# A change to a kernel

A Trainium2 kernel in raw Bass. Each change is traced through the code before it is run; then its result is given, and at the end why.

## The inputs

The reference program's inputs, by name, type and shape:

~~~text
x: float32 [2048, 128]
adj: float32 [2048, 2048]
L0_gnn_W_proj: float32 [128, 128]
L0_gnn_b_proj: float32 [128]
L0_gnn_W_gcn: float32 [128, 128]
L0_gnn_b_gcn: float32 [128]
L0_ffn_Wg: float32 [128, 8]
L0_ffn_bg: float32 [8]
L0_ffn_bias: float32 [8]
L0_ffn_W1: float32 [8, 128, 256]
L0_ffn_b1: float32 [8, 256]
L0_ffn_W2: float32 [8, 256, 128]
L0_ffn_b2: float32 [8, 128]
L1_gnn_w: float32 [128, 128]
L1_ffn_ln1_w: float32 [128]
L1_ffn_ln2_w: float32 [128]
L1_ffn_wq: float32 [128, 128]
L1_ffn_wk: float32 [64, 128]
L1_ffn_wv: float32 [64, 128]
L1_ffn_wo: float32 [128, 128]
L1_ffn_router_w: float32 [8, 128]
L1_ffn_w1: float32 [8, 341, 128]
L1_ffn_w2: float32 [8, 128, 341]
L1_ffn_w3: float32 [8, 341, 128]
~~~

## The kernel

This version passes the check below. Parts that the changes do not touch are left out, as marked.

~~~python
from contextlib import ExitStack
import concourse.bass as bass
from concourse import mybir
F32 = mybir.dt.float32
F16 = mybir.dt.float16
BF16 = mybir.dt.bfloat16
I32 = mybir.dt.int32
ALU = mybir.AluOpType
ACT = mybir.ActivationFunctionType
AX_X = mybir.AxisListType.X
P = 128
T = 2048
D = 128
NT = T // P
CW = 512
NC = T // CW
# ... lines 17 to 25 left out
E1 = 8
H1 = 341
# ... lines 28 to 30 left out
EARLY = GTS[0] + GTS[1]
FIRST = (2 * EARLY * P - E1 * (P - 1) + P - 1) // P
SLOTS = (2 * T + E1 * (P - 1)) // P
IDS = ((0, FIRST), (FIRST, SLOTS))
OPEN_END = 2 * EARLY + E1
# ... lines 36 to 42 stand in the diff
HD = 32
SX = 32.0
SW = 256.0
SH = 8.0
SQ = 8.0
class Chain:
# ... lines 49 to 55 left out
    def turn(self, i, per):
# ... lines 57 to 60 left out
    def turn_ends(self, per):
        assert self.here == per, (self.here, per)
# ... lines 63 to 66 left out
def program(nc, x_in, adj_t, adj_in, w_proj, b_proj, w_gcn, b_gcn, f0_wg, f0_bg, f0_bias, f0_w1, f0_b1,
            f0_w2, f0_b2, g1_w, ln1, ln2, wq, wk, wv, wo, w_router, f1_w1, f1_w2, f1_w3, cos_t, sin_t, out):
    with ExitStack() as ctx:
# ... lines 70 to 73 left out
        A = sb("A", [P, NT, T])
        x = sb("x", [P, NT, D])
        xn = sb("xn", [P, NT, D])
        G = sb("G", [P, NT, D])
# ... lines 78 to 87 left out
        wg16 = sb("wg16", [P, 2, 8], F16)
# ... lines 89 to 100 left out
        factor = sb("factor", [P, 4])
# ... lines 102 to 145 left out
        watt = R[:, o:o + 456].bitcast(F16).rearrange("p (s n) -> p s n", s=2)
        WQ, WQR, WK, WKR, WV, WR = 0, 128, 256, 320, 384, 448
        o += 456
        A16 = A[:, :, :].bitcast(F16)
        KQ = 3 * HD
        def slot(c, j, n=1):
            return A[:, j:j + n, CW * c:CW * c + CW]
        def half(c, j, k):
            return A16[:, j, 2 * CW * c + CW * k:2 * CW * c + CW * k + CW]
# ... lines 155 to 158 left out
        def values(t, kv):
            o = CW * (t // TPC) + NKV * HD * (t % TPC) + HD * kv
            return A[:, 3, o:o + HD]
        def q16(c, part):
            return half(c, 4, part)
        def k16(c, part):
            return half(c, 5, part)[0:NKV * HD]
        rope = slot(0, 6, 6)
        yT = A[:, 0, :].rearrange("p (c t) -> p c t", c=NC)
        o_sb = [A[:, 1, CW * c:CW * c + CW] for c in range(NC)]
        d_sb = [A[:, j, CW * c:CW * c + CW] for c, j in ((1, 14), (1, 15), (0, 14), (3, 15))]
        squares = A[:, 14, 0:CW].rearrange("p (t d) -> p t d", t=TPC)
        Pb = slot(3, 6, 8).rearrange("p (b h) t -> p b h t", b=2)
        THREE_FROM = 3 * TPC
        def probabilities(n, pair):
            b = n % 2 if n < THREE_FROM else n % 3
            if b == 2:
                return A[:, 4 + pair, 0:2 * CW].rearrange("p (h t) -> p h t", h=2)
# ... lines 177 to 181 left out
        pm = A[:, 15, o:o + NH * TPC * NC].rearrange("p (h q b) -> p h q b", h=NH, q=TPC)
        o += NH * TPC * NC
        m32 = A[:, 15, o:o + 16].rearrange("p (h q) -> p h q", h=NH)
        o = 4 * T + 848
        ident_b = R[:, o:o + 64].bitcast(BF16)
        ident_h = R[:, o + 64:o + 128].bitcast(F16)
# ... lines 188 to 200 stand in the diff
        def row_of(which, t):
            return (second_rows if which else first_rows)[:, t, :]
        G_flat = G[:, :, :].rearrange("p t d -> p (t d)")
# ... lines 204 to 213 stand in the diff
        def loaded_target(n):
            return slot_rows(n)[:, D + 1:D + 2].bitcast(I32)
        silu_sb = [A[:, 6 + n, 3 * CW:3 * CW + 3 * P] for n in range(2)]
        g32 = [A[:, 8 + n, 3 * CW:3 * CW + 3 * P] for n in range(2)]
        g16 = [A16[:, 10 + n // 2, 6 * CW + CW * (n % 2):6 * CW + CW * (n % 2) + 3 * P] for n in range(6)]
        x16 = [A16[:, 13, 6 * CW + P * n:6 * CW + P * n + P] for n in range(4)]
        def slot_out(n):
            return A[:, n // 16, P * (n % 16):P * (n % 16) + P]
        def pair_rows(c):
            return A[:, 14 + c // 2, 2 * CW * (c % 2):2 * CW * (c % 2) + 2 * CW]
        def free_cols(c, a, n):
            return A[:, 3, CW * c + CW // 2 + a:CW * c + CW // 2 + a + n]
# ... lines 226 to 233 left out
        many, pos_i = [v.bitcast(F16) for v in many], [v.bitcast(I32) for v in pos_i]
# ... lines 235 to 238 left out
        ids_of = lambda v: [v[:, a:b] for a, b in IDS]
        expert_f, expert_i = ids_of(table(1, 152, SLOTS)), ids_of(table(1, 192, SLOTS).bitcast(I32))
        block_f, block_i = ids_of(table(0, 0, SLOTS)), ids_of(table(0, 40, SLOTS).bitcast(I32))
        o = 4 * T + 848 + 512
        lower_h, ones_h = R[:, o:o + 64].bitcast(F16), R[:, o + 64:o + 128].bitcast(F16)
        upto = R[:, o + 128:o + 192].rearrange("p (a b) -> p a b", b=E1)
        slot_no = R[0:1, o + 192:o + 192 + SLOTS]
        sevens = R[0:1, o + 232:o + 232 + SLOTS - FIRST].bitcast(I32)
        filled, touched = R[0:1, o + 256:o + 256 + EARLY], R[0:1, o + 272:o + 272 + NT]
        expert_no, region = R[:, o + 288:o + 296], R[:, o + 296:o + 304]
        scratch = A[0:1, 14, 2 * CW + H1 + 1:2 * CW + H1 + 1 + (SLOTS - FIRST) * 3 * E1]
        empty_rows = xn[:, :, :].rearrange("p t d -> p (t d)")[:, 0:EMPTY_ROWS * RW].rearrange("p (b w) -> p b w", w=RW)
        spare, target = R[:, o + 304:o + 304 + SLOTS].bitcast(I32), R[:, o + 344:o + 344 + SLOTS].bitcast(I32)
        assert o + 384 <= 5 * T
        xT16 = xT[:, :].bitcast(F16)
        xT16 = xT[:, :].bitcast(F16)
        lg1 = R[:, 2 * NT * RW:2 * NT * RW + 10 * NT * 8].rearrange("p (n t e) -> p n t e", n=10, e=8)
# ... lines 256 to 262 stand in the diff
        s_small = sem("small_loaded")
        s_A = [sem(f"adj_tile_{j}_loaded") for j in range(NT)]
        s_const = sem("constants_made")
# ... lines 266 to 301 left out
        s_ld0 = [sem(f"expert0_weights_slot{i}") for i in range(2)]
# ... lines 303 to 344 left out
        s_klo = sem("key_low_ready")
# ... lines 346 to 357 left out
        s_pv = sem("probabilities_used")
# ... lines 359 to 366 left out
        s_route = sem("router_steps")
        s_re = sem("router_exp_ready")
        s_whi = sem("expert1_weights_high")
        s_wlo = sem("expert1_weights_low")
        s_h1 = sem("gate_unit_product")
        s_h3 = sem("up_unit_product")
# ... lines 373 to 378 left out
        s_sT = sem("slot_rows_transposed")
        s_sxh = sem("slot_rows_high")
        s_sxl = sem("slot_rows_low")
        s_yc = sem("slot_output_copied")
# ... lines 383 to 395 stand in the diff
        def last_step(c, j):
            return j == (TPC * c - 1 if c else 0)
        def max_units(c):
# ... lines 399 to 403 left out
        before = {(0, 0): [("w", 3)],
                  (0, 1): [("v", 2), ("qa", 2), ("qb", 2), ("qsum", 2)],
                  (0, 2): [("qlow", 2), ("ka", 2), ("kb", 2), ("ksum", 2)],
                  (0, 3): [("klow", 2)],
                  (1, 0): [("qa", 3), ("qb", 3), ("qsum", 3)],
                  (1, 1): [("qlow", 3), ("ka", 3), ("kb", 3), ("ksum", 3)],
# ... lines 410 to 430 left out
        for c in range(NC):
# ... lines 432 to 435 left out
            for turn, step in enumerate(own):
                units = todo[(turn - late) * per_step:(turn + 1 - late) * per_step] if turn >= late else []
                if turn == len(own) - 1 and todo:
                    units = neg_units(c + 1)
                units = before.get((c, turn), []) + units + behind.get((c, turn), []) + chain_units.get((c, turn), [])
# ... lines 441 to 452 left out
        for c in range(NC):
            mine = [n for n, step in enumerate(steps) if step[0] == c]
            pool_steps += mine[:-DIRECT[c]] if c < NC - 1 else []
        sum_no = {n: 2 * k for k, n in enumerate(pool_steps)}
# ... lines 457 to 459 left out
        summed = [sum(2 for n in pool_steps if steps[n][0] <= c) for c in range(NC)]
# ... lines 461 to 463 left out
        ROUTE_BASE = (0, 28, 74, 120)
        EXPERTS_KNOWN = (ROUTE_BASE[1] + 37, ROUTE_BASE[2] + 42)
        BLOCKS_KNOWN = (ROUTE_BASE[1] + 41, ROUTE_BASE[3])
        X_BANK, GATE_BANK, UP_BANK, Y_BANK = 6, 0, 2, 4
# ... lines 468 to 481 stand in the diff
        first = [(wmat[:, 0, :], w_proj), (wmat[:, 1, :], w_gcn), (cols[:, 0:1], b_proj)]
        small = [
            (wmat[:, 2, :], g1_w), (cols[:, 1:2], b_gcn), (cols[:, 2:3], ln1), (cols[:, 3:4], ln2),
# ... lines 485 to 487 left out
        def many_entries(eng):
            eng.wait_ge(s_flag, 1)
            return eng.If(eng.value_load(flag[0:1, 0:1], min_val=0, max_val=1) > 0)
        def pick(chain, dve, n, L, lg):
# ... lines 492 to 496 left out
            chain(dve.tensor_tensor(key, eq, rev[:, :, :], ALU.mult))
            chain(dve.reduce_max(km, key, AX_X))
# ... lines 499 to 504 stand in the diff
            chain(eng.tensor_tensor(lg[:, 6], lg[:, 3], bc(w1), ALU.mult))
            chain(eng.tensor_tensor(lg[:, 7], lg[:, 4], bc(w2), ALU.mult))
            return eng.tensor_tensor(comb[:, :, :], lg[:, 6], lg[:, 7], ALU.add)
        @block.sync
        def _(sp):
            for g in range(NC):
                w = slice(TPC * g, TPC * g + TPC)
                sp.dma_start(x[:, w, :], x_in[:, w, :]).then_inc(s_x[g], 16)
# ... lines 513 to 523 left out
            for j in range(NT):
                sp.dma_start(A[:, j, :], adj_t[j]).then_inc(s_A[j], 16)
                for i in ROWS_BEHIND.get(j, ()):
                    load_rows(i)
            def load_expert0(s, e):
                sp.dma_start(st_w1[:, s, :], f0_w1[bass.ds(e, 1), :, :].rearrange("a p h -> (a p) h")).then_inc(s_ld0[s], 16)
                sp.dma_start(st_w2[:, s, :, :], f0_w2[bass.ds(e, 1), :, :, :].rearrange("a p k d -> (a p) k d")).then_inc(s_ld0[s], 16)
                sp.dma_start(st_b1[:, s, :], f0_b1[bass.ds(e, 1), :, :].rearrange("a p k -> (a p) k")).then_inc(s_ld0[s], 16)
            with many_entries(sp):
                sp.dma_start(a_row, adj_in[0]).then_inc(g_load, 16)
                with sp.Fori(1, NT) as i:
                    sp.wait_ge(g_sq, i)
                    sp.dma_start(a_row, adj_in[bass.ds(i, 1), :, :].rearrange("a p t -> (a p) t")).then_inc(g_load, 16)
# ... lines 537 to 554 left out
            sp.wait_ge(s_add0, E0 * NC + 2)
            for dst, src in ((cos_sb, cos_t), (sin_sb, sin_t)):
                for h in range(NH):
# ... lines 558 to 566 stand in the diff
                             ).then_inc(s_ld1[s], 16)
            def stack(c, of_queries):
                done, src, dst, heads, order = ((s_qlo, q16, queries, NH, (0, 1, 0)) if of_queries else
                                                (s_klo, k16, keys, NKV, (0, 0, 1)))
                sp.wait_ge(done, c + 1)
                for n, part in enumerate(order):
                    for h in range(heads):
                        sp.dma_start(dst(c, h)[HD * n:HD * n + HD], src(c, part)[HD * h:HD * h + HD]).then_inc(s_stack[c], 16)
            def stack_row_max(c):
                sp.wait_ge(s_negT, c + 1)
                for j in range(NH // 2):
# ... lines 578 to 621 stand in the diff
                o = ENDS[b] - BATCHES[b]
# ... lines 623 to 637 stand in the diff
                             src.rearrange("(t p n) d -> p t (n d)", t=TPC, n=2)).then_inc(s_pair[0], 16)
            def load_pairs_of_tile(q):
                t = TPC * (NC - 1) + q
                sp.dma_start(pair_rows(NC - 1)[:, 2 * D * q:2 * D * q + 2 * D],
                             slots_out[2 * P * t:2 * P * (t + 1), :].rearrange("(p n) d -> p (n d)", n=2)).then_inc(s_pair[1 + q], 16)
            def store(c):
                sp.wait_ge(s_fin, c + 1)
                sp.dma_start(out[:, TPC * c:TPC * c + TPC, :], x[:, TPC * c:TPC * c + TPC, :]).then_inc(s_out, 16)
            def store_tile(q):
# ... lines 647 to 664 stand in the diff
            for c in range(NC - 1):
                store(c)
            sp.wait_ge(s_scat[1], 16 * (SLOTS - OPEN_END))
# ... lines 668 to 673 left out
        def _(pool):
# ... lines 675 to 677 left out
            for n, v in enumerate((SW, 1.0, SH)):
                pool.memset(factor[:, n:n + 1], v)
# ... lines 680 to 699 left out
            def times(out, v, n):
                f = factor[:, n:n + 1]
# ... lines 702 to 704 left out
            def split_expert0(s, count, free):
                pool.wait_ge(s_ld0[s], 48 * count)
                times(st_w1[:, s], st_w1[:, s], 0)
                chain(times(flat0(st_w2, s), flat0(st_w2, s), 0))
# ... lines 709 to 713 left out
                pool.tensor_tensor(w1l[:, s], st_w1[:, s], w1h[:, s], ALU.subtract).then_inc(s_w1s, 1)
                chain(times(flat0(w2h, s), flat0(st_w2, s), 1))
                pool.tensor_tensor(w2l[:, s], st_w2[:, s], w2h[:, s], ALU.subtract).then_inc(s_w2, 1)
# ... lines 717 to 756 left out
            pool.iota(slot_no, pattern=[[1, SLOTS]], base=0, **whole)
            pool.iota(spare, pattern=[[P, SLOTS]], base=2 * T, channel_multiplier=1)
            pool.iota(sevens, pattern=[[0, SLOTS - FIRST]], base=E1 - 1, channel_multiplier=0).then_inc(s_made, 1)
            def rows_root(g):
# ... lines 761 to 767 left out
                pool.tensor_tensor(rd[:, w], rd[:, w], rstd[:, w], ALU.mult).then_inc(s_rstd, 1)
                pool.wait_ge(s_rstd, 3 * NC + g + 1)
                for kv in range(NKV):
# ... lines 771 to 781 stand in the diff
                for pair in range(2):
                    last = pool.memset(head_sums(c, pair), 0.0)
                last.then_inc(s_zero, 1)
# ... lines 785 to 808 left out
            chain(pool.tensor_scalar(factor[:, 3:4], cols[:, 3:4], SW, None, ALU.mult))
            pool.wait_ge(s_agg1, NC)
            pool.memset(v2[:, :, 2, :], 0.0).then_inc(s_made, 1)
            for n in pool_steps:
# ... lines 813 to 820 stand in the diff
                if turn and (c, turn) in LOW_AT:
                    low_weights(LOW_AT[(c, turn)])
                if (c, turn) == (1, 5):
                    router_root(0)
                if (c, turn) == (1, 2):
                    pool.wait_ge(s_hn, NC)
                    pool.wait_ge(s_kr, NC)
                    for which, rows in enumerate((first_rows, second_rows)):
                        last = pool.iota(rows[:, :, D + 1].bitcast(I32), pattern=[[2 * P, NT]], base=which, channel_multiplier=2)
                    last.then_inc(s_made, 1)
            def scatter_rows(g, t, which):
                late = int(g == GROUPS - 1)
                pool.indirect_dma_start(out=slots_in[:, :],
                                        out_offset=bass.IndirectOffsetOnAxis(ap=pos_i[g][:, GTS[g] * which + t:GTS[g] * which + t + 1], axis=0),
                                        in_=row_of(which, TILES[g].start + t), in_offset=None, bounds_check=BLOCKS * P - 1).then_inc(s_in[late], 16)
            def low_hidden(n):
                pool.wait_ge(s_ghi, n + 1)
                pool.tensor_tensor(g16[2 * (n % 3) + 1], g32[n % 2], g16[2 * (n % 3)], ALU.subtract).then_inc(s_glo, 1)
            def scatter_output(n):
                g = 0 if n < OPEN_END else 1
                pool.wait_ge(s_yc, n + 1)
                pool.indirect_dma_start(out=slots_out[:, :],
                                        out_offset=bass.IndirectOffsetOnAxis(ap=loaded_target(n) if n < FIRST else target[:, n:n + 1], axis=0),
                                        in_=slot_out(n), in_offset=None,
                                        bounds_check=2 * T + SLOTS * P - 1).then_inc(s_scat[g], 16)
            low_weights(5)
            low_weights(6)
# ... lines 848 to 850 left out
            pool.wait_ge(s_empty, AGAIN + 32)
            def scatter_group(g):
                pool.wait_ge(s_route, ROUTE_BASE[g] + POSITIONED)
# ... lines 854 to 860 left out
            low_weights(7)
# ... lines 862 to 865 left out
            chain(pool.tensor_copy(second_rows[:, TILES[2], 0:D], first_rows[:, TILES[2], 0:D]))
# ... lines 867 to 870 left out
            pool.wait_ge(s_route, ROUTE_BASE[2] + POSITIONED)
# ... lines 872 to 882 left out
        def _(act):
# ... lines 884 to 891 left out
            def row_sums(i):
                act.wait_ge(s_row[row_buffer(i)], 16 * sum(row_buffer(k) == row_buffer(i) for k in range(i + 1)))
                act.activation(row_tile(i), row_tile(i), ACT.Copy, accum_out=sm[:, 11, i:i + 1]).then_inc(s_rs, 1)
# ... lines 895 to 909 left out
            with many_entries(act):
                with act.Fori(0, NT) as i:
                    act.wait_ge(g_sq, i + 1)
                    act.activation(f_row, f_row, ACT.Tanh).then_inc(g_tanh, 1)
                    for q in range(4):
                        act.wait_ge(g_tr, 4 * i + q + 1)
                        act.wait_ge(g_mm, 4 * i + q + 1)
                        act.activation(rT[:, q % 2, :], ps[:, 6 + q % 2, :], ACT.Copy).then_inc(g_cp, 1)
                act.wait_ge(g_mm, 4 * NT + 2)
                features(g_feat)
            def high_parts(n):
                g = n % NC
                act.wait_ge(s_tr, NC + n + 1)
                act.activation(xh[:, CW * g:CW * g + CW], ps[:, 2 + n % 2, :], ACT.Copy, scale=SX).then_inc(s_xhi, 1)
            act.sem_inc(s_relu, 4)
            def relu(i, gg, k):
# ... lines 926 to 929 left out
                act.activation(h32[:, u % 4, :], ps[:, H_BANKS[u % 4], :], ACT.Relu, bias=b1[:, s, k:k + 1],
                               scale=1.0 / (SX * SW))
                act.activation(hh_hi[:, gg % 4, k, :], ps[:, H_BANKS[u % 4], :], ACT.Relu, bias=b1s[:, s, k:k + 1],
                               scale=SH / (SX * SW)).then_inc(s_relu, 1)
            def bias2_copy(half):
                act.wait_ge(s_cT, half + 1)
                act.activation(combT[:, 2 * CW * half:2 * CW * half + 2 * CW], ps[0:8, 4:6, :], ACT.Copy).then_inc(s_cTc, 1)
            act.wait_ge(s_ld0[0], 48)
# ... lines 938 to 940 left out
            act.activation(flat0(w2h, 0), flat0(st_w2, 0), ACT.Copy, scale=SW).then_inc(s_b1s, 1)
# ... lines 942 to 970 left out
            def aggregate_copy(c):
# ... lines 972 to 974 left out
                act.activation(hagg[:, c % 2, :], ps[:, c % 2, :], ACT.Copy).then_inc(s_hagg, 1)
# ... lines 976 to 978 left out
            def high1(c):
                act.wait_ge(s_tr1, c + 1)
                act.activation(th[:, CW * c:CW * c + CW], ps[:, 3, :], ACT.Copy, scale=SX).then_inc(s_thi, 1)
            def high_queries(c):
                act.wait_ge(s_qr, c + 1)
                act.activation(q16(c, 0), rope[:, 2, :], ACT.Copy).then_inc(s_qhi, 1)
            def values_and_high_keys(c):
                act.wait_ge(s_vp, c + 1)
                act.activation(A[:, 3, CW * c:CW * c + TPC * NKV * HD], ps[:, 3, 0:TPC * NKV * HD],
                               ACT.Copy, scale=1.0 / (SX * SW)).then_inc(s_V, 1)
                high_keys(c)
            def high_keys(c):
                act.wait_ge(s_kr, c + 1)
                act.activation(k16(c, 0), rope[0:NKV * HD, 5, :], ACT.Copy).then_inc(s_khi, 1)
# ... lines 993 to 1005 left out
            def high_of_rows(c):
                act.wait_ge(s_rm, unit_no[("tr", c)] + 1)
                act.activation(th[:, CW * c:CW * c + CW], ps[:, unit_bank[("tr", c)], :], ACT.Copy, scale=SX).then_inc(s_thi, 1)
            def router_rows(c, which):
# ... lines 1010 to 1012 left out
                for t in range(TPC * c, TPC * c + TPC):
                    last = act.activation(row_of(which, t)[:, 0:D], xn[:, t, :], ACT.Copy, scale=rd[:, t:t + 1])
# ... lines 1015 to 1020 left out
                    last = act.activation(squares[:, q, :], xn[:, t, :], ACT.Square, accum_out=sm[:, 9, t:t + 1])
                last.then_inc(s_squares, 1)
# ... lines 1023 to 1037 stand in the diff
                    act.wait_ge(s_h3, n - 1)
                act.activation(x16[2 * (n % 2)], ps[:, x_bank(n), 0:P], ACT.Copy, scale=SX).then_inc(s_sxh, 1)
            for n, (c, j) in enumerate(steps):
                t0 = max(0, P * (j - TPC * c))
                for pair in range(2):
# ... lines 1043 to 1047 left out
                    act.activation(probabilities(n, pair)[:, :, t0:CW], ps[:, 2 * pair:2 * pair + 2, t0:CW], ACT.Exp,
                                   scale=1.0 / (SQ * SQ * float(HD) ** 0.5)).then_inc(s_p, 1)
                for what in units_at[(c, j)]:
                    if what[0] == "t":
                        act.wait_ge(s_rm, unit_no[what] + 1)
                        act.activation(th[:, CW * what[1]:CW * what[1] + CW], ps[:, unit_bank[what], :], ACT.Copy,
                                       scale=SX).then_inc(s_thi, 1)
# ... lines 1055 to 1066 left out
                turn = n - 2 * c * (c + 1)
                if (c, turn) in PREPARE_AT:
                    high_weights(PREPARE_AT[(c, turn)])
                if last_step(c, j):
                    act.wait_ge(s_den, min(c + 1, NC - 1))
                    act.wait_ge(s_pv, n + 1)
                    act.activation(d_sb[c], ps[:, 7, :], ACT.Copy)
                    act.activation(o_sb[c], ps[:, 6, :], ACT.Copy).then_inc(s_od, 1)
            def silu(n):
                act.wait_ge(s_h1, n + 1)
                if n >= 2:
                    act.wait_ge(s_hh, n - 1)
                act.activation(silu_sb[n % 2], ps[:, GATE_BANK + n % 2, 0:3 * P], ACT.Silu, scale=1.0 / (SX * SW)).then_inc(s_silu, 1)
            def high_hidden(n):
# ... lines 1081 to 1083 left out
                act.activation(g16[2 * (n % 3)], g32[n % 2], ACT.Copy).then_inc(s_ghi, 1)
            def copy_output(n):
                act.wait_ge(s_y1, n + 1)
                act.activation(slot_out(n), ps[:, Y_BANK + n % 2, 0:P], ACT.Copy, scale=slot_rows(n)[:, D:D + 1]).then_inc(s_yc, 1)
            slot_high(0)
            row_squares()
            for k in range(SLOTS):
                if k == 1:
                    high_of_rows(NC - 1)
                if k + 1 < SLOTS:
# ... lines 1094 to 1101 left out
            high_hidden(SLOTS - 1)
            for n in range(SLOTS - 3, SLOTS):
                copy_output(n)
        @block.tensor
        def _(pe):
# ... lines 1107 to 1329 left out
            def unit(what):
# ... lines 1331 to 1376 left out
                elif what[0] == "rank":
                    g = what[1]
                    gt, te = GTS[g], TE[g]
                    pe.wait_ge(s_route, ROUTE_BASE[g] + CHOSEN)
# ... lines 1381 to 1483 left out
            for n, step in enumerate(steps):
# ... lines 1485 to 1496 left out
                for part in order:
                    if part in among:
                        upto = min(len(todo), among[part] if ends else -(-len(todo) * among[part] // len(among)))
# ... lines 1500 to 1502 left out
                    if part == "values":
                        times_values(n)
                    elif part == "ones":
                        denominators(n)
# ... lines 1507 to 1515 stand in the diff
                    pe.wait_ge(s_od, NC)
# ... lines 1517 to 1524 stand in the diff
                    if n < 2:
                        pe.wait_ge(s_p, 2 * len(steps))
                    else:
                        pe.wait_ge(free, n - 1)
                    for k, (k0, r) in enumerate(KS1):
# ... lines 1530 to 1546 stand in the diff
                else:
                    pe.wait_ge(s_yc, n - 1)
                hi, lo = g16[2 * (n % 3)], g16[2 * (n % 3) + 1]
                i = 0
                for k, (_, r) in enumerate(KS1):
                    for a, part in ((hi, 0), (hi, 1), (lo, 0)):
                        o = 3 * D * part + D * k
                        last = pe.matmul(ps[:, Y_BANK + n % 2, 0:P], a[0:r, P * k:P * k + P],
                                         w2[0:r, bass.ds(e, 1), o:o + D].rearrange("p a d -> p (a d)"),
# ... lines 1556 to 1561 left out
            for k in range(SLOTS + 2):
                if k + 1 < SLOTS:
                    slot_transpose(k + 1)
                if k < SLOTS:
# ... lines 1566 to 1575 left out
        def _(dve):
# ... lines 1577 to 1593 left out
            for g in range(NC):
                dve.wait_ge(s_x[g], 16)
# ... lines 1596 to 1601 left out
            def square(j):
                dve.wait_ge(s_A[j], 16)
# ... lines 1604 to 1625 left out
            split(wg16[:, 0, :], wg16[:, 1, :], wg32[:, :], SW).then_inc(s_wg, 1)
# ... lines 1627 to 1666 left out
            def low_parts(n):
                g = n % NC
                dve.wait_ge(s_xhi, n + 1)
                dve.scalar_tensor_tensor(out=xl[:, CW * g:CW * g + CW], in0=ps[:, 2 + n % 2, :], scalar=SX,
                                         in1=xh[:, CW * g:CW * g + CW], op0=ALU.mult, op1=ALU.subtract).then_inc(s_xlo, 1)
            def low_weights(lo, src, hi):
                dve.scalar_tensor_tensor(out=lo, in0=src, scalar=SW, in1=hi, op0=ALU.mult, op1=ALU.subtract).then_inc(s_w00, 1)
# ... lines 1674 to 1700 left out
            def low(i, gg):
                for k in range(K0):
# ... lines 1703 to 1705 left out
                    dve.scalar_tensor_tensor(out=hh_lo[:, gg % 4, k, :], in0=h32[:, u % 4, :], scalar=SH,
                                             in1=hh_hi[:, gg % 4, k, :], op0=ALU.mult, op1=ALU.subtract).then_inc(s_hlo, 1)
# ... lines 1708 to 1730 left out
            def turn(i, first, last):
                for gg in range(2 * NC):
# ... lines 1733 to 1736 left out
                    if first and gg == 1:
                        pick(chain, dve, 1, lg[:, 5], lg)
                        dve.tensor_tensor(sm[:, 2], sm[:, 1], sm[:, 0], ALU.subtract).then_inc(s_diff, 1)
# ... lines 1740 to 1778 left out
            dve.wait_ge(s_attw, AGAIN + 16 * (2 * NH + 5))
# ... lines 1780 to 1809 left out
            def layer1_rows(c):
# ... lines 1811 to 1818 left out
                if c == 0:
                    dve.wait_ge(s_empty, AGAIN + 32)
                normalise(3 * NC + c + 1, c, x, xn)
            def low1(c):
                dve.wait_ge(s_thi, c + 1)
                dve.scalar_tensor_tensor(out=tl[:, CW * c:CW * c + CW], in0=ps[:, 3, :], scalar=SX,
                                         in1=th[:, CW * c:CW * c + CW], op0=ALU.mult, op1=ALU.subtract).then_inc(s_tlo, 1)
            def rotate(c, parts, b0, ready, done, high_done, low_done, dst):
# ... lines 1827 to 1835 left out
                dve.tensor_tensor(dst(c, 1), rope[0:parts, b0 + 2, :], dst(c, 0), ALU.subtract).then_inc(low_done, 1)
# ... lines 1837 to 1942 left out
            def route(step, w, n):
# ... lines 1944 to 1952 left out
                if at:
                    dve.wait_ge(s_route, at)
# ... lines 1955 to 1998 left out
                i.then_inc(s_route, 1)
            def unit(what):
# ... lines 2001 to 2033 left out
                elif what[0] == "tr":
# ... lines 2035 to 2039 left out
                    dve.scalar_tensor_tensor(out=tl[:, CW * c:CW * c + CW], in0=ps[:, bank, :], scalar=SX,
                                             in1=th[:, CW * c:CW * c + CW], op0=ALU.mult, op1=ALU.subtract).then_inc(s_rmf, 1)
# ... lines 2042 to 2051 left out
                elif what[0] == "t":
                    c = what[1]
                    dve.wait_ge(s_thi, c + 1)
                    dve.scalar_tensor_tensor(out=tl[:, CW * c:CW * c + CW], in0=ps[:, bank, :], scalar=SX,
                                             in1=th[:, CW * c:CW * c + CW], op0=ALU.mult, op1=ALU.subtract).then_inc(s_rmf, 1)
# ... lines 2057 to 2069 left out
                elif what[0] in ("qlow", "klow"):
# ... lines 2071 to 2074 left out
                    dve.tensor_tensor(dst(c, 1), rope[0:parts, b0 + 2, :], dst(c, 0), ALU.subtract).then_inc(low_done, 1)
                    dve.wait_ge(low_done, c + 1)
                elif what[0] == "v":
                    c = what[1]
                    dve.tensor_scalar(A[:, 3, CW * c:CW * c + TPC * NKV * HD], ps[:, bank, 0:TPC * NKV * HD],
                                      1.0 / (SX * SW), None, ALU.mult).then_inc(s_rmf, 1)
                elif what[0] == "logit":
                    c = what[1]
                    dve.tensor_scalar(lg1[:, 0, TPC * c:TPC * c + TPC], ps[:, bank, 0:8 * TPC].rearrange("p (t e) -> p t e", e=8),
                                      1.0 / (SX * SW), None, ALU.mult).then_inc(s_rmf, 1)
# ... lines 2085 to 2105 left out
            def mean_square(g):
                w = slice(TPC * g, TPC * g + TPC)
                dve.wait_ge(s_squares, SQUARES + 1)
                dve.tensor_scalar(ve[:, w], sm[:, 9, w], 1.0 / D, EPS_RMS, ALU.mult, ALU.add).then_inc(s_ms, 1)
# ... lines 2110 to 2126 left out
            def hidden(n):
                dve.wait_ge(s_silu, n + 1)
                dve.wait_ge(s_h3, n + 1)
# ... lines 2130 to 2134 left out
            def low_hidden(n):
# ... lines 2136 to 2138 left out
                dve.tensor_tensor(g16[2 * (n % 3) + 1], g32[n % 2], g16[2 * (n % 3)], ALU.subtract).then_inc(s_glo, 1)
            def slot_low(n):
# ... lines 2141 to 2143 left out
                dve.scalar_tensor_tensor(out=x16[2 * (n % 2) + 1], in0=ps[:, x_bank(n), 0:P], scalar=SX, in1=x16[2 * (n % 2)],
                                         op0=ALU.mult, op1=ALU.subtract).then_inc(s_sxl, 1)
            def add_pairs(c):
                dve.wait_ge(s_pair[0], AGAIN + 16 * (NC - 1))
# ... lines 2148 to 2173 left out
            def add_pairs_of_tile(q):
                before = (16 * 3 * (E0 // 2), 16 * 3 * (E0 // 2), AGAIN, AGAIN + 16 * (2 * NH + 5))[q]
                dve.wait_ge(s_pair[1 + q], before + 16)
# ... lines 2177 to 2179 left out
                dve.tensor_tensor(mine, y[:, D:2 * D], mine, ALU.add).then_inc(s_fin, 1)
# ... lines 2181 to 2220 left out
~~~

## The check

Each version is built for the chip and then run in the instruction-level simulator with its race detector on. The run must end, and the outputs must be finite and agree with the reference within bounds. A version can fail by a data race, a semaphore race, a deadlock, NaN or inf, wrong values, a read of memory that it has not written, or a refusal by the build. The simulator fills memory that was never written with NaN and refuses most reads of bytes that still belong to an earlier tile.

## Change 1, to the kernel above

~~~diff
--- before.py
+++ after.py
@@ -36,7 +36,6 @@
 BLOCKS = E1 * NT
 EMPTY_ROWS = 8
 RW = D + 2
-W13 = 4 * H1
 W2C = 2 * 3 * D
 NH = 4
 NKV = 2
@@ -188,13 +187,11 @@
         mask_ts = R[:, o + 128:o + 192].bitcast(BF16)
         mask_st = R[:, o + 192:o + 256].bitcast(BF16)
         neg_rows = R[0:NH * TPC, o + 256:o + 256 + 64 * NC].bitcast(F16).rearrange("p (c t) -> p c t", c=NC)
-        v13 = A[:, 6:10, 2 * CW:2 * CW + H1].rearrange("p (s m) h -> p s m h", s=2)
-        v2 = A[:, 10:12, 2 * CW:2 * CW + 3 * D].rearrange("p s (k d) -> p s k d", k=3)
-        v13s = A16[:, 12:16, 4 * CW:4 * CW + 2 * H1].rearrange("p (s n) w -> p s n w", s=2)
+        v13 = A[:, 14:16, 2 * CW:2 * CW + 2 * H1]
+        v2 = A[:, 6:12, 2 * CW - D:2 * CW].rearrange("p (s k) d -> p s k d", s=2)
         w2 = A16[:, 6:6 + E1, 2 * CW:2 * CW + W2C]
-        w13_at = [(6, 0), (8, 0), (10, 0), (12, 0), (6, 4 * CW), (8, 4 * CW)]
-        WB = len(w13_at)
-        w13 = [A16[:, j:j + 2, o:o + 2 * H1] for j, o in w13_at]
+        w13 = [A16[:, 6:6 + E1, o:o + 2 * H1] for o in (0, 4 * CW)]
+        PREPARED = (6, 7, 0, 1, 2, 3, 4, 5)
         first_rows = R[:, 0:NT * RW].rearrange("p (t w) -> p t w", w=RW)
         second_rows = R[:, NT * RW:2 * NT * RW].rearrange("p (t w) -> p t w", w=RW)
         ROWS_AT = 2 * NT * RW + 10 * NT * 8
@@ -204,10 +201,10 @@
         HOMES = [(15, G_flat), (7, A[:, 4, 2 * CW:]), (7, A[:, 5, 2 * CW:]), (10, R[:, ROWS_AT:])]
         homes = [home[:, RW * n:RW * n + RW] for count, home in HOMES for n in range(count)]
         assert len(homes) == SLOTS and ROWS_AT + 10 * RW <= 4 * T
-        XB = 6
-        BATCHES = (1, 2, 3, 3, 4, 4, 1, 3, 4, 4, 4, 4, 2)
+        XB = 12
+        BATCHES = (1, 2, 3, 3, 4, 4, 1, 3, 4, 4, 5, 5)
         ENDS = [sum(BATCHES[:b + 1]) for b in range(len(BATCHES))]
-        assert ENDS[5] == FIRST and ENDS[-1] == SLOTS
+        assert len(BATCHES) == XB and ENDS[5] == FIRST and ENDS[-1] == SLOTS
         batch_of = [b for b, count in enumerate(BATCHES) for _ in range(count)]
         def slot_rows(n):
             return homes[n]
@@ -256,7 +253,6 @@
         th, tl = xT16[:, 0:T], xT16[:, T:2 * T]
         slots_in = nc.dram_tensor("slots_in", ((BLOCKS + 1) * P, RW), F32, kind="Internal").ap()
         slots_out = nc.dram_tensor("slots_out", (2 * T + SLOTS * P, D), F32, kind="Internal").ap()
-        w_split = nc.dram_tensor("w_split", (E1, P, W13), F16, kind="Internal").ap()
         ps = ctx.enter_context(nc.psum_tensor("ps", [P, 8, CW], F32))
         s_x = [sem(f"x_chunk{g}_loaded") for g in range(NC)]
         s_first = sem("first_operands_loaded")
@@ -383,13 +379,13 @@
         s_fn2 = sem("second_rows_ready")
         s_fin = sem("pairs_added")
         AGAIN = 16
-        s_xr, s_w13l = [*s_A[0:4], s_A[10], s_A[15]], s_A[4:4 + WB]
-        assert len(s_xr) == XB and WB <= 6
+        s_xr = [*s_A[0:11], s_A[15]]
+        assert len(s_xr) == XB
         s_squares, SQUARES = s_first, 16 * 3
         s_empty, s_ld1, s_attw = s_A[11], s_A[12:14], s_A[14]
         s_in = [sem(f"rows_scattered_{w}") for w in ("early", "late")]
         s_scat = [sem(f"outputs_scattered_{w}") for w in ("early", "late")]
-        s_wst, s_pair = s_x[0:2], [s_x[2], *s_ld0, s_x[3], s_attw]
+        s_pair = [s_x[2], *s_ld0, s_x[3], s_attw]
         steps = [(c, j) for c in range(NC) for j in [*range(TPC * c + TPC - 1, TPC * c - 1, -1), *range(TPC * c)]]
         def first_step(c, j):
             return j == TPC * c + TPC - 1
@@ -468,14 +464,13 @@
         def x_bank(n):
             return Y_BANK + 1 - n if n < 2 else X_BANK
         inverse_rows = A[:, 14, 0:CW]
-        PREPARE_AT = {(0, 1): 0, (0, 2): 1, (0, 3): 2, (1, 2): 3, (1, 5): 4, (2, 4): 5, (2, 8): 6, (3, 4): 7}
+        PREPARE_AT = {(0, 1): 0, (0, 2): 1, (1, 3): 2, (1, 5): 3, (2, 1): 4, (2, 4): 5, (2, 8): 6, (3, 4): 7}
         OUT_FIRST = 2
         ON_SCALAR = 2
         LOW_ON_POOL = 13
         LOW_IN_FRONT = 5
         PACE = 2 * (len(steps) - len([c for c, _ in steps if c == NC - 1]) + 11)
-        ROWS_AHEAD = 6
-        LOW_AT = {(0, 1): 0, (0, 2): 1, (1, 0): 2, (1, 2): 3, (1, 5): 4}
+        LOW_AT = {(0, 1): 0, (0, 2): 1, (1, 4): 2, (1, 6): 3, (2, 2): 4}
         STEP_BOUNDS = (0, 6, CHOSEN, 21, POSITIONED, 32, 36, 40, 42, 44, ROUTE_STEPS[2])
         STEPS_AT = {2 + n: ends for n, ends in enumerate(zip(STEP_BOUNDS, STEP_BOUNDS[1:]))}
         block = ctx.enter_context(nc.Block())
@@ -499,6 +494,7 @@
             chain(dve.tensor_tensor(hot, key, bc(km), ALU.is_equal))
             if n == 0:
                 chain(dve.scalar_tensor_tensor(out=lg[:, 5], in0=hot, scalar=NEG, in1=L, op0=ALU.mult, op1=ALU.add))
+        by_k = lambda v: v.rearrange("p (k d) -> p k d", k=3)
         flat0 = lambda v, s: v[:, s].rearrange("p k d -> p (k d)")
         def combine_weights(chain, eng, w1, w2, lg):
             bc = lambda v: v.unsqueeze(2).broadcast_to([P, NT, 8])
@@ -558,9 +554,13 @@
                     sp.dma_start(dst[HD * h:HD * h + HD, :], src).then_inc(s_attw, 16)
             for dst, src in ((wq32, wq), (wk32, wk), (wv32, wv), (wo32, wo), (wr32, w_router)):
                 sp.dma_start(dst, src).then_inc(s_attw, 16)
-            def load_expert1(s, e):
-                sp.dma_start(v13[:, s, 0, :], f1_w1[bass.ds(e, 1), :, :].rearrange("a p h -> (a p) h")).then_inc(s_ld1[s], 16)
-                sp.dma_start(v13[:, s, 1, :], f1_w3[bass.ds(e, 1), :, :].rearrange("a p h -> (a p) h")).then_inc(s_ld1[s], 16)
+            def load_expert1(n):
+                s, e = n % 2, PREPARED[n]
+                if n >= 2:
+                    sp.wait_ge(s_wlo, n - 1)
+                for m, w in enumerate((f1_w1, f1_w3)):
+                    sp.dma_start(v13[:, s, H1 * m:H1 * m + H1], w[bass.ds(e, 1), :, :].rearrange("a p h -> (a p) h")
+                                 ).then_inc(s_ld1[s], 16)
                 sp.dma_start(v2[:, s, 0:2, :], f1_w2[bass.ds(e, 1), 0:2 * P, :].rearrange("a (k p) d -> (a p) k d", p=P)
                              ).then_inc(s_ld1[s], 16)
                 sp.dma_start(v2[0:KS1[2][1], s, 2, :], f1_w2[bass.ds(e, 1), 2 * P:H1, :].rearrange("a p d -> (a p) d")
@@ -578,44 +578,26 @@
                     row = A16[KQ:KQ + 1, j, 2 * CW * c:2 * CW * c + 2 * CW]
                     sp.dma_start(row, neg_rows[2 * TPC * j:2 * TPC * (j + 1), c, :]
                                  ).then_inc(s_nrow[c], 16)
-            def store_split(e):
-                sp.wait_ge(s_wlo, e + 1)
-                sp.dma_start(w_split[e, :, 0:W13].rearrange("p (n w) -> p n w", n=2), v13s[:, e % 2]).then_inc(s_wst[e % 2], 16)
-                if e + 2 < E1:
-                    load_expert1(e % 2, e + 2)
             for c in range(2):
                 stack(c, True)
                 stack(c, False)
             stack_row_max(0)
             sp.wait_ge(s_made, 3)
-            load_expert1(0, 0)
-            load_expert1(1, 1)
-            store_split(0)
+            load_expert1(0)
+            load_expert1(1)
+            load_expert1(2)
             stack(2, True)
-            store_split(1)
+            load_expert1(3)
             stack(2, False)
             stack_row_max(1)
-            store_split(2)
             stack(3, True)
             stack(3, False)
-            store_split(3)
-            store_split(4)
+            load_expert1(4)
+            load_expert1(5)
             stack_row_max(2)
+            load_expert1(6)
             stack_row_max(3)
-            for e in (5, 6, 7):
-                store_split(e)
-            for s in range(2):
-                sp.wait_ge(s_wst[s], AGAIN + 16 * (E1 // 2))
-            def load_first(n):
-                g = 0 if n < FIRST else 1
-                i = n - IDS[g][0]
-                if i == 0:
-                    sp.wait_ge(s_route, EXPERTS_KNOWN[g])
-                if n >= WB:
-                    sp.wait_ge(s_h3, n - WB + 1)
-                e = sp.value_load(expert_i[g][0:1, i:i + 1], min_val=0, max_val=E1 - 1)
-                sp.dma_start(w13[n % WB], w_split[bass.ds(e, 1), :, :].rearrange("a p (n w) -> (a p) n w", n=2)
-                             ).then_inc(s_w13l[n % WB], 16)
+            load_expert1(7)
             blocks_in = slots_in.rearrange("(b p) w -> b p w", p=P)
             def load_slot_rows(b):
                 g = 0 if ENDS[b] <= FIRST else 1
@@ -623,15 +605,13 @@
                 i = o - IDS[g][0]
                 if i == 0:
                     sp.wait_ge(s_route, BLOCKS_KNOWN[g])
-                if b >= XB:
-                    sp.wait_ge(s_sT, ENDS[b - XB])
                 _, places = nc.values_load_multi_w_load_instructions(block_i[g][0:1, i:i + BATCHES[b]], (mybir.EngineType.SP,),
                                                                      min_val=0, max_val=BLOCKS)
                 if i == 0:
                     sp.wait_ge(s_in[g], 16 * 2 * (EARLY, NT - EARLY)[g])
                 for n, place in zip(range(o, ENDS[b]), places):
                     sp.dma_start(slot_rows(n), blocks_in[bass.ds(place, 1), :, :].rearrange("a p w -> (a p) w")
-                                 ).then_inc(s_xr[b % XB], 16)
+                                 ).then_inc(s_xr[b], 16)
             def load_pairs(c):
                 src = slots_out[2 * P * TPC * c:2 * P * TPC * (c + 1), :]
                 sp.dma_start(pair_rows(c).rearrange("p (t w) -> p t w", t=TPC),
@@ -647,18 +627,10 @@
                 t = TPC * (NC - 1) + q
                 sp.wait_ge(s_fin, NC + q)
                 sp.dma_start(out[:, t, :], x[:, t, :]).then_inc(s_out, 16)
-            for n in range(WB):
-                load_first(n)
             sp.wait_ge(s_negT, NC)
             sp.wait_ge(s_od, NC - 1)
-            for b in range(4):
+            for b in range(len(BATCHES)):
                 load_slot_rows(b)
-            b = 4
-            for n in range(WB, SLOTS):
-                load_first(n)
-                if b < len(BATCHES) and n - WB + ROWS_AHEAD >= ENDS[b] - BATCHES[b]:
-                    load_slot_rows(b)
-                    b += 1
             sp.wait_ge(s_scat[0], 16 * OPEN_END)
             for c in range(NC - 1):
                 load_pairs(c)
@@ -771,11 +743,11 @@
                     last = pool.memset(keys(g, kv)[KQ:KQ + 1], 16.0)
                 last.then_inc(s_mc, 1)
                 pool.wait_ge(s_mc, g + 2)
-            def low_weights(e):
-                pool.wait_ge(s_whi, e + 1)
-                h = v13s[:, e % 2].rearrange("p n (m h) -> p n m h", m=2)
-                pool.tensor_tensor(h[:, 1], v13[:, e % 2], h[:, 0], ALU.subtract)
-                pool.tensor_tensor(w2[:, e, 3 * D:W2C], flat0(v2, e % 2), w2[:, e, 0:3 * D], ALU.subtract).then_inc(s_wlo, 1)
+            def low_weights(n):
+                e = PREPARED[n]
+                pool.wait_ge(s_whi, n + 1)
+                pool.tensor_tensor(w13[1][:, e, :], v13[:, n % 2], w13[0][:, e, :], ALU.subtract)
+                pool.tensor_tensor(by_k(w2[:, e, 3 * D:W2C]), v2[:, n % 2], by_k(w2[:, e, 0:3 * D]), ALU.subtract).then_inc(s_wlo, 1)
             def clear_sums(c):
                 if c:
                     pool.wait_ge(s_od, c)
@@ -813,8 +785,6 @@
                 c, turn = steps[n][0], n - 2 * steps[n][0] * (steps[n][0] + 1)
                 if turn == 0:
                     clear_sums(c)
-                if (c, turn) == (1, 0):
-                    low_weights(LOW_AT[(1, 0)])
                 add_to_sums(n)
                 if c == 0 and turn == 2:
                     rows_root(NC - 1)
@@ -1023,15 +993,15 @@
             def router_exp(n, w):
                 act.wait_ge(s_route, ROUTE_BASE[n] + 2)
                 act.activation(lg1[:, 2, w], lg1[:, 6, w], ACT.Exp).then_inc(s_re, 1)
-            def high_weights(e):
-                act.wait_ge(s_ld1[e % 2], AGAIN + 64 * (e // 2 + 1))
-                if e >= 2:
-                    act.wait_ge(s_wst[e % 2], AGAIN + 16 * (e // 2))
-                flat2 = v2[:, e % 2].rearrange("p k d -> p (k d)")
-                act.activation(v13s[:, e % 2, 0].rearrange("p (m h) -> p m h", m=2), v13[:, e % 2], ACT.Copy, scale=factor[:, 3:4])
-                act.activation(w2[:, e, 0:3 * D], flat2, ACT.Copy, scale=SW)
-                act.activation(v13[:, e % 2], v13[:, e % 2], ACT.Copy, scale=factor[:, 3:4])
-                act.activation(flat2, flat2, ACT.Copy, scale=SW).then_inc(s_whi, 1)
+            def high_weights(n):
+                s, e = n % 2, PREPARED[n]
+                act.wait_ge(s_ld1[s], AGAIN + 64 * (n // 2 + 1))
+                if n == 2:
+                    act.wait_ge(s_klo, NC)
+                act.activation(w13[0][:, e, :], v13[:, s], ACT.Copy, scale=factor[:, 3:4])
+                act.activation(by_k(w2[:, e, 0:3 * D]), v2[:, s], ACT.Copy, scale=SW)
+                act.activation(v13[:, s], v13[:, s], ACT.Copy, scale=factor[:, 3:4])
+                act.activation(v2[:, s], v2[:, s], ACT.Copy, scale=SW).then_inc(s_whi, 1)
             def slot_high(n):
                 act.wait_ge(s_sT, n + 1)
                 if n >= 2:
@@ -1507,9 +1477,9 @@
                     elif part in range(NH) and n + 1 < len(steps):
                         scores(n + 1, part)
             def rows_there(b):
-                return AGAIN + 16 * sum(BATCHES[b % XB:b + 1:XB])
+                return AGAIN + 16 * BATCHES[b]
             def slot_transpose(n):
-                pe.wait_ge(s_xr[batch_of[n] % XB], rows_there(batch_of[n]))
+                pe.wait_ge(s_xr[batch_of[n]], rows_there(batch_of[n]))
                 if n == 0:
                     pe.wait_ge(s_rmf, last_of_steps)
                 elif n == 2:
@@ -1517,8 +1487,15 @@
                 elif n > 2:
                     pe.wait_ge(s_sxl, n)
                 pe.transpose(ps[:, x_bank(n), 0:P], slot_rows(n)[:, 0:D], ident[:, :]).then_inc(s_sT, 1)
+            expert = {}
             def hidden1(n):
-                pe.wait_ge(s_w13l[n % WB], AGAIN + 16 * (n // WB + 1))
+                g = 0 if n < FIRST else 1
+                i = n - IDS[g][0]
+                if n == 0:
+                    pe.wait_ge(s_wlo, E1)
+                if i == 0:
+                    pe.wait_ge(s_route, EXPERTS_KNOWN[g])
+                expert[n] = pe.value_load(expert_i[g][0:1, i:i + 1], min_val=0, max_val=E1 - 1)
                 pe.wait_ge(s_sxl, n + 1)
                 hi, lo = x16[2 * (n % 2)], x16[2 * (n % 2) + 1]
                 for m, (bank, free, ready) in enumerate(((GATE_BANK, s_silu, s_h1), (UP_BANK, s_hh, s_h3))):
@@ -1530,17 +1507,11 @@
                         for i, (part, a) in enumerate(((0, hi), (0, lo), (1, hi))):
                             w = r if m else P
                             o = H1 * m + k0
-                            last = pe.matmul(ps[0:w, bank + n % 2, P * k:P * k + P], w13[n % WB][:, part, o:o + w], a,
+                            last = pe.matmul(ps[0:w, bank + n % 2, P * k:P * k + P], w13[part][:, bass.ds(expert[n], 1), o:o + w].rearrange("p a w -> p (a w)"), a,
                                              start=i == 0, stop=i == 2, skip_group_check=True)
                     last.then_inc(ready, 1)
             def output1(n):
-                if n == 0:
-                    pe.wait_ge(s_wlo, E1)
-                g = 0 if n < FIRST else 1
-                i = n - IDS[g][0]
-                if i == 0:
-                    pe.wait_ge(s_route, EXPERTS_KNOWN[g])
-                e = pe.value_load(expert_i[g][0:1, i:i + 1], min_val=0, max_val=E1 - 1)
+                e = expert.pop(n)
                 pe.wait_ge(s_glo, n + 1)
                 if n < 2:
                     pe.wait_ge(s_rmf, last_of_steps)
~~~

### Trace

1. Inventory, in diff order.
- `W13` and `w_split` go.
- `v13` moves to `A[:, 14:16, 1024:1706]`, and `v2` to `A[:, 6:12, 896:1024]`.
- `v13s` goes. `w13` becomes two resident tables over slots 6 to 13, at fp32 columns 0..341 and 1024..1365.
- `XB` becomes 12, and `BATCHES` has 12 entries.
- `s_xr` takes 12 semaphores. `s_w13l` and `s_wst` go.
- `PREPARE_AT` and `LOW_AT` shift, and `ROWS_AHEAD` goes.
- `load_expert1(n)` waits on `s_wlo`. The split stores and `load_first` go, and slot row loads lose their `s_sT` wait.
- Pool `low_weights` and Activation `high_weights` write `w13` and `w2` directly. The pool call at (1, 0) goes.
- PE `hidden1` takes the expert value and waits for `s_wlo` 8. `output1` pops the value.

2. Counts. The batches 1+2+3+3+4+4 give 17, and 1+3+4+4+5+5 gives 22, together 39. With T=2048 and E1=8, `SLOTS = (4096+1016)//128` = 39. `s_xr` has 11+1 = 12 entries, so each batch has its own semaphore. `rows_there(11)` is 16+80, matching five DMAs of 16 after the first use. The dropped `s_sT` wait guarded only semaphore reuse, since each `homes[n]` is separate, so its removal is harmless.

3. Weight load counts. Each `load_expert1` issues four DMAs on `s_ld1[s]`, which is 64. `high_weights(0)` waits AGAIN+64, n=6 waits AGAIN+256, and n=7 the same on the other semaphore. Reuse of a half: n=2 waits `s_wlo` 1 (low 0 done), n=3 waits 2, n=7 waits 6 (low 5 done). The low step itself waits `s_whi`, so both the in-place scaling and the subtraction precede the reload.

4. Static overlaps inside slots 6 to 13, in fp32 columns: `w13[0]` 0..341, `w2` 512..896, `v2` 896..1024, `w13[1]` 1024..1365, `Pb` 1536..2048. These are disjoint. `rope` is slots 6..11, columns 0..512. Does `w13[0]` trample it? n=0 and 1 are experts 6 and 7, slots 12 and 13, outside rope. n=2 is expert 0, slot 6, and `act.wait_ge(s_klo, NC)` is there for it. The printed `before` table puts the last `ksum` at (1, 1), and n=2 comes at (1, 3). The q-low of chunk 3 is also listed at (1, 1). That suspicion closes, as far as the printed order goes.

5. Does SP block? Load 2 waits low 0, at pool turn (0, 1). Load 3 waits low 1, at (0, 2). Load 4 waits low 2 at (1, 4), and load 5 waits low 3 at (1, 6). `stack_row_max(2)` comes next and is needed for the scores of (2, 0), issued in (1, 7). Load 6 waits low 4 at (2, 2), before `stack_row_max(3)`, which is needed for (3, 0). Load 7 waits low 5, which pool runs after its loop, and `high_weights(7)` sits at (3, 4). There is no cycle. One dependence stays open: (1, 6) must be in `pool_steps`, and `DIRECT` is left out.

6. PE operands. `w13[part][:, bass.ds(expert[n], 1), o:o + w]` with the rearrange has the same form as `w2` in `output1`. Both tables are complete after `pe.wait_ge(s_wlo, E1)`: the eighth pool increment follows all eight high steps. Was the removed DRAM route carrying another order? Its stores wrote `w_split` only, which has no reader left; its waits for `s_wlo` also held SP's slot row loads behind all eight low steps. `v2[:, s, 2, :]` past row 85 is the zero left by `pool.memset(v2[:, :, 2, :], 0.0)`, and the loads wait `s_made` 3, so nothing there is unwritten.

7. Now slot 15. `v13[:, 1]` is `A[:, 15, 1024:1706]`, since H1 m + H1 reaches 682. The fourth `d_sb` entry is `(3, 15)`, that is `A[:, 15, 1536:2048]`. They share columns 1536..1706 on all partitions. The old `v13s` reached only fp32 column 1365 of slot 15, and the old `v13` was in slots 6 to 9, so this overlap is new.

8. When is each used? `d_sb[3]` is written at Activation's last step of c=3: `act.wait_ge(s_den, min(c + 1, NC - 1))`, i.e. 3, then `act.wait_ge(s_pv, n + 1)`, then `act.activation(d_sb[c], ps[:, 7, :], ACT.Copy)`. The last use of `v13[:, 1]` is pool's `low_weights(7)`, reading all 682 columns. It stands after the pool loop, after low 5 and 6 and after `scatter_group`, whose wait is `s_route` at `ROUTE_BASE[g] + POSITIONED`.

9. Does anything order low 7 before that write? Activation's own `high_weights(7)` at (3, 4) precedes the write in its queue, but it only starts low 7. The wait in it needs `s_wlo` 6, so it covers low 5 at most. `s_den` 3 and `s_pv` do not name low 7. PE's `s_wlo` 8 wait is in `hidden1(0)`, after the attention steps that release `s_pv`. SP never waits beyond `s_wlo` 6. The engines are independent streams joined only by semaphores, as the Trainium skill's architecture page says, so the pool read and the Activation write are unordered in the printed code. If the write wins, the low half of expert 5's up weights is also wrong.

10. Slot 14 likewise. `scratch` begins at 1024+342 = 1366 and runs 22·24 = 528 columns to 1894 on partition 0. `v13[:, 0]` covers 1024..1706, so 1366..1706 is shared. Previously `v13s` stopped at 1365, just below. The last use of that half is pool's low 6, after the c=2 sums. The route steps that form the slot tables are on another engine, and their uses of scratch are left out. Load 7's `s_wlo` 6 does not cover low 6. This is a second probable unordered pair, whose instant is not visible.

11. `pm` and `m32` also lie in slot 15, but their offset is left out, so nothing is concluded there.

12. Weighing. Counts, semaphore reuse, operand forms and SP order hold. The full-partition overlap of `d_sb[3]` with the second staging half has no ordering wait in the printed lines, and scratch against the first half has the same shape. A race detector should report one of these before any number is compared. An omitted (1, 6) pool turn would hang instead, but rests on an unseen constant. The forecast is a data race.

Verdict before the run: it fails with a data race (chance of passing: 12 in 100).

### Result

The version failed with a data race.

~~~text
RaceCondition: Single-core race (core 0)
WRITE(A) without proper synchronization with prior op READ(A) which is Pool instruction #228, but this WRITE is only synchronized with Pool instructions through #219.
Prior Instruction I-1360 :  PL TensorTensor wait:S[expert1_weights_high]>=8 out=[dt.float16@A_set+47104:[[65536, 128], [1, 682]]] in=[dt.float32@A_set+31744:[[32768, 128], [1, 682]], dt.float16@A_set+45056:[[65536, 128], [1, 682]]] op=AluOpType.subtract 
Current Instruction I-2469 : ACT Activation wait:S[probabilities_used]>=40 out=[dt.float32@A_set+32256:[[32768, 128], [1, 512]]] in=[dt.float32@ps_set+3584:[[4096, 128], [1, 512]], 0, 1, 0] func=ActivationFunctionType.Copy 
~~~

## Trying a fix

Steps 7 to 9 found it: Pool #228 is `low_weights(7)` reading `v13[:, 1]` (byte 31744), and I-2469 writes `d_sb[3]` (byte 32256). Activation must wait for `s_wlo` at `E1`; the Pool read had already run, so that wait can be met.

~~~diff
--- before.py
+++ after.py
@@ -1039,4 +1039,6 @@
                     high_weights(PREPARE_AT[(c, turn)])
                 if last_step(c, j):
+                    if c == NC - 1:
+                        act.wait_ge(s_wlo, E1)
                     act.wait_ge(s_den, min(c + 1, NC - 1))
                     act.wait_ge(s_pv, n + 1)
~~~

The eighth `s_wlo` increment follows both Pool reads of half 1, so the write of `d_sb[3]` is ordered behind them. The reported order shows `low_weights(7)` starting without that write, which speaks against a deadlock. The main risk is `scratch` over `v13[:, 0]` in slot 14, whose users are left out; no race on it was reported before this one, though its use may come later. `pm` is a smaller risk. Chance of passing: 72 in 100.

The patched version passed the check.

The pass confirms that Activation's wait for `s_wlo` at `E1` orders the copy and hangs nothing; the patched version was not run on a chip. It cures the fault and gives up any overlap of the chunk 3 copies with `low_weights(7)`.

"byte 31744" and "byte 32256" are float32 element offsets. No race was reported on the pair `scratch` and `v13[:, 0]`, but the printed lines do not show what orders it.

## Why change 1 failed

The rule, from the Trainium skill's architecture page, is that engines run independently and only semaphores order them. The same copy stands in the kernel before the change, where placement protected it: the old `v13` was in slots 6 to 9, and `v13s` in slot 15 ended at column 1365.

A chip could be harmed: if the copy wins, denominators enter expert 5's low up-weights.

The trace in hindsight. The forecast was right, and by the real cause: step 7 found the overlap and step 9 the missing order.

In step 9, "The wait in it needs `s_wlo` 6" holds only by way of SP: `high_weights(7)` waits for `s_ld1[1]` at AGAIN+256 = 272, and `load_expert1(7)`, which supplies the last 64 of that count, waits for `s_wlo` 7-1 = 6. The conclusion, low 5 at most, stands.

Step 8's place for `low_weights(7)` "after `scatter_group`" rests partly on left-out lines; only its definition is printed before the call.

Step 10's second pair, `scratch` 1366..1894 against `v13[:, 0]` 1024..1706, recounts correctly. The patched version keeps that overlap and no race was reported, so its order likely lies in left-out lines. That pass also settles step 5's (1, 6) doubt against a hang; step 11 stays without a finding.

To carry over. When a staging buffer is moved or widened inside a hand-packed tensor, intersect its new columns with every other view of that slot. For each overlap that two engines use and at least one of them writes, find the waits, direct or through other engines, that put the completion of the earlier use before the later one. A wait that shows only that the inputs of the earlier use are ready is not enough.
